# A change to a kernel

A Trainium2 kernel in raw Bass. Each change is traced through the code before it is run; then its result is given, and at the end why.

## The inputs

The reference program's inputs, by name, type and shape:

~~~text
x: float32 [16, 128, 256]
itok_B_0_6: int32 [16]
L0_cond_W: float32 [256, 256]
L0_cond_A: float32 [8, 16, 256]
L0_cond_Bm: float32 [8, 256, 16]
L0_cond_scalings: float32 [8]
L0_ffn_gate_w: float32 [32, 256]
L0_ffn_Wg: float32 [32, 256, 96]
L0_ffn_Wu: float32 [32, 256, 96]
L0_ffn_Wd: float32 [32, 96, 256]
L0_ffn_cWg: float32 [16, 256, 128]
L0_ffn_cWu: float32 [16, 256, 128]
L0_ffn_cWd: float32 [16, 128, 256]
~~~

## The kernel

This version passes the check below. Parts that the changes do not touch are left out, as marked.

~~~python
from contextlib import ExitStack
import concourse.bass as bass
from concourse import mybir
F32 = mybir.dt.float32
F32R = mybir.dt.float32r
F16 = mybir.dt.float16
BF16 = mybir.dt.bfloat16
I32 = mybir.dt.int32
U32 = mybir.dt.uint32
# ... lines 10 to 15 stand in the diff
SMALL_SCALE = 0.05
UNROLL = 4
SIGMOID_FLOOR = -87.4
def moe_kernel(nc, x_blocks, x_rows, adapter_index, cond_w, cond_a, cond_b, scalings, gate,
               large_up, small_up, large_down, small_down, cond_rank, out):
    GROUPS, _, KC, _ = x_blocks.shape
    BLOCKS = GROUPS * UNROLL
    D = KC * P
    TOKENS = BLOCKS * P
    EXPERTS = gate.shape[2]
    CHUNKS = small_down.shape[1]
    INTER = large_down.shape[0]
    CINTER = small_down.shape[0]
    HID = INTER + CINTER
    RANK = cond_rank
    ADAPTERS = P // RANK
    TILES = (TOKENS * TOP_K + EXPERTS * (P - 1)) // P
    ITERS = -(-TILES // UNROLL)
    SPLIT_FIRST = CHUNKS * 5 // 8
    POOL_SPLITS = SPLIT_FIRST - 4
    LAST = TILES - (ITERS - 1) * UNROLL
# ... lines 37 to 51 stand in the diff
        def sem(name):
            return ctx.enter_context(nc.semaphore(name))
        bank = [ctx.enter_context(nc.psum_tensor(f"bank{i}", [P, 512], F32)) for i in range(8)]
# ... lines 55 to 62 stand in the diff
        w_low = sb("w_low", [P, CHUNKS, KC, 2 * CINTER], F32R)
        with ExitStack() as early:
            def sb_early(name, shape, dt=F32):
                return early.enter_context(nc.sbuf_tensor(name, shape, dt))
# ... lines 67 to 78 left out
            index_c = sb_early("index_c", [P, BLOCKS])
            adapter_scale = sb_early("adapter_scale", [P, BLOCKS])
# ... lines 81 to 86 stand in the diff
            wanted = sb_early("wanted", [P, UNROLL, 8])
            chosen = sb_early("chosen", [P, EXPERTS, UNROLL], BF16)
            chosen_sum = sb_early("chosen_sum", [P, EXPERTS, UNROLL], BF16)
            chosen_before = sb_early("chosen_before", [P, GROUPS + 1, EXPERTS], BF16)
            keyed = sb_early("keyed", [P, UNROLL, EXPERTS])
            group_key = sb_early("group_key", [P, UNROLL, EXPERTS])
            top_key = sb_early("top_key", [P, UNROLL, 8])
            key_int = sb_early("key_int", [P, 2, UNROLL, TOP_K], I32)
        with ExitStack() as late:
            def sb_late(name, shape, dt=F32):
# ... lines 97 to 104 stand in the diff
            tile_end = sb_late("tile_end", [P, EXPERTS])
            slot_base = sb_late("slot_base", [P, EXPERTS])
            key = sb_late("key", [P, BLOCKS, EXPERTS])
            key_base = sb_late("key_base", [P, EXPERTS])
            top_slot = sb_late("top_slot", [P, BLOCKS, 8])
            slot_int = sb_late("slot_int", [P, 2, BLOCKS, TOP_K], I32)
# ... lines 111 to 132 stand in the diff
        tile_expert = sb("tile_expert", [P, 1])
# ... lines 134 to 144 stand in the diff
        silu_g = sb("silu_g", [P, 2, HID])
        hidden = sb("hidden", [P, 2, HID])
# ... lines 147 to 149 left out
        small_down_loaded = sem("small_down_loaded")
        small_up_loaded = sem("small_up_loaded")
# ... lines 152 to 158 stand in the diff
        constants_made = sem("constants_made")
        x_loaded = [sem(f"x_loaded{g}") for g in range(GROUPS)]
        xa_ready = sem("xa_ready")
        xa_scaled = sem("xa_scaled")
        hT_ready = sem("hT_ready")
# ... lines 164 to 181 stand in the diff
        counts_ready = sem("counts_ready")
        vec = sem("vec")
        tile_hots = sem("tile_hots")
        hots_used = sem("hots_used")
        table_ready = sem("table_ready")
        tile_expert_ready = sem("tile_expert_ready")
        expert_row_ready = sem("expert_row_ready")
        expert_table_ready = sem("expert_table_ready")
# ... lines 190 to 196 stand in the diff
        silu_ready = sem("silu_ready")
        hidden_ready = sem("hidden_ready")
        hiddenT_ready = sem("hiddenT_ready")
        hiddenT_copied = sem("hiddenT_copied")
# ... lines 201 to 208 stand in the diff
        positions = bank[6][:, 0:EXPERTS * UNROLL].rearrange("p (e u) -> p e u", u=UNROLL)
        def ahead(j, last, before_last):
            left = (LAST if last else UNROLL + LAST if before_last else COLUMNS) - j
            return left > 2
        block = ctx.enter_context(nc.Block())
        @block.sync
        def _(sp):
            def load_x(g):
                sp.dma_start(xT[:, g, :, :], x_blocks[g]).then_inc(x_loaded[g], 16)
            sp.dma_start(w_a[:, :, :], cond_a).then_inc(small_loaded, 16)
            load_x(0)
            sp.dma_start(w_cond[:, :, :], cond_w).then_inc(small_loaded, 16)
            sp.dma_start(index_sb[:, :], adapter_index).then_inc(small_loaded, 16)
            sp.dma_start(scaling_sb[:, :], scalings).then_inc(small_loaded, 16)
            sp.dma_start(w_b[:, :], cond_b).then_inc(small_loaded, 16)
            sp.dma_start(w_gate[:, :, :], gate).then_inc(small_loaded, 16)
# ... lines 225 to 263 stand in the diff
                      allow_small_or_imprecise_dtypes=True).then_inc(iotas_made, 1)
            pool.iota(iota_row[:, :], [[1, P]], base=0, channel_multiplier=0,
                      allow_small_or_imprecise_dtypes=True).then_inc(iotas_made, 1)
            pool.iota(iota_half[:, :], [[1, P]], base=0, channel_multiplier=0,
                      allow_small_or_imprecise_dtypes=True).then_inc(iotas_made, 1)
            pool.iota(token_value[:, :], [[P, BLOCKS]], base=1, channel_multiplier=1,
# ... lines 270 to 277 stand in the diff
            pool.memset(reset_e[:, :, 0:1], 0.0).then_inc(constants_made, 1)
            pool.memset(reset_b[:, :, 1:UNROLL], 1.0).then_inc(constants_made, 1)
            pool.memset(reset_b[:, :, 0:1], 0.0).then_inc(constants_made, 1)
# ... lines 281 to 286 stand in the diff
                for k in range(TOP_K - POOL_HOTS, TOP_K):
                    ins = pool.tensor_scalar(row_hot[:, b, k, :], iota_half[:, :], slot_row[:, b, k:k + 1],
                                             token_value[:, b:b + 1], ALU.is_equal, ALU.mult)
# ... lines 290 to 338 stand in the diff
            act.wait_ge(small_up_loaded, 16)
            act.wait_ge(rows_placed, GROUPS)
# ... lines 341 to 384 stand in the diff
            def chain(ins):
                steps[0] += 1
                ins.then_inc(vec, 1)
                dve.wait_ge(vec, steps[0])
            dve.wait_ge(iotas_made, 6)
# ... lines 390 to 403 left out
            def scale_xa(g):
                dve.wait_ge(xa_ready, g + 1)
                dve.tensor_tensor(xa[:, :, :], bank[0][:, :].rearrange("p (u t) -> p u t", u=UNROLL),
# ... lines 407 to 413 stand in the diff
                done = [0]
                def link(ins):
                    done[0] += 1
                    ins.then_inc(route_step, 1)
# ... lines 418 to 423 stand in the diff
                dve.sem_inc(vector_turns, 1)
                for j in range(UNROLL):
                    last = dve.max(top8[:, j, :], score[:, j, 0:EXPERTS])
                link(last)
                link(dve.tensor_copy(wanted[:, :, 0:TOP_K], top8[:, :, 0:TOP_K]))
                dve.sem_inc(vector_turns, 1)
# ... lines 430 to 437 stand in the diff
                                            flat(chosen[:, :, :]), 0.0, ALU.mult, ALU.add))
                dve.tensor_tensor(chosen_before[:, bass.ds(g + 1, 1), :].rearrange("p o e -> p (o e)"),
# ... lines 440 to 445 stand in the diff
                    done[0] += 1
                    ins.then_inc(place_step, 1)
                    dve.wait_ge(place_step, g * PLACE_STEPS + done[0])
                blocks = bass.ds(g * UNROLL, UNROLL)
                dve.wait_ge(positions_ready, g + 1)
# ... lines 451 to 457 stand in the diff
                dve.tensor_copy(key[:, blocks, :], group_key[:, :, :])
                link(last)
                link(dve.tensor_copy(key_int[:, 0, :, :], top_key[:, :, 0:TOP_K]))
                link(dve.tensor_scalar(key_int[:, 1, :, :], key_int[:, 0, :, :], P - 1, None, ALU.bitwise_and))
                dve.tensor_copy(slot_row[:, blocks, :], key_int[:, 1, :, :]).then_inc(rows_placed, 1)
                assert done[0] == PLACE_STEPS
                dve.wait_ge(rows_placed, g + 1)
                for j in range(UNROLL):
                    b = bass.ds(g * UNROLL + j, 1)
                    for k in range(TOP_K - POOL_HOTS):
                        ins = dve.tensor_scalar(row_hot[:, b, k, :].rearrange("p o t -> p (o t)"), iota_half[:, :],
                                                slot_row[:, b, k:k + 1].rearrange("p o k -> p (o k)"),
# ... lines 470 to 481 stand in the diff
            chain(dve.tensor_scalar(tiles_int[:, 1, :], tiles_int[:, 0, :], 7, None, ALU.arith_shift_right))
            chain(dve.tensor_copy(expert_tiles[:, :], tiles_int[:, 1, :]))
# ... lines 484 to 496 left out
            def make_tile_hots(r, first=False):
                for s in range(RING):
# ... lines 499 to 501 left out
                    dve.tensor_tensor(tile_hot[:, s, :, :],
                                      iota_half[:, 0:COLUMNS].unsqueeze(1).broadcast_to([P, TOP_K, COLUMNS]),
                                      slot_tile[:, b, :].rearrange("p o k -> p (o k)").unsqueeze(2)
                                      .broadcast_to([P, TOP_K, COLUMNS]), ALU.is_equal).then_inc(tile_hots, 1)
# ... lines 506 to 508 left out
            chain(dve.tensor_scalar(past[:, :], tile_end[:, :], part_index[:, 0:1], None, ALU.is_le))
# ... lines 510 to 519 stand in the diff
                    .then_inc(low_by_vector, 1)
# ... lines 521 to 523 left out
            row = bank[1][0:1, 0:COLUMNS + UNROLL].rearrange("p (i u) -> p i u", u=UNROLL)
            dve.tensor_copy(expert_table[0:1, :, 0:UNROLL], row[:, 0:ITERS, :])
# ... lines 526 to 542 stand in the diff
            for c in range(SPLIT_FIRST, CHUNKS):
                make_low(c)
            def split_low(t, j):
                dve.wait_ge(high_made, t + 1)
                dve.tensor_tensor(tileT_low[:, j % 2, :, :], tileT[:, j % 2, :, :],
                                  tileT_high[:, j % 2, :, :].bitcast(F32), ALU.subtract).then_inc(low_made, 1)
            def copy_tileT(t, j, first=False):
                dve.wait_ge(tileT_ready, t + 1)
# ... lines 551 to 554 left out
            def multiply(t, j, first=False):
# ... lines 556 to 558 left out
                dve.tensor_tensor(hidden[:, j % 2, :], silu_g[:, j % 2, :], bank[2 + j % 2][:, HID:2 * HID],
                                  ALU.mult).then_inc(hidden_ready, 1)
            def copy_hiddenT(t, j, first=False):
                dve.wait_ge(hiddenT_ready, t + 1)
                if not first:
# ... lines 564 to 570 stand in the diff
                    if ahead(j, last, before_last):
                        copy_tileT(t + 2, j + 2)
# ... lines 573 to 625 stand in the diff
            pe.wait_ge(constants_made, 11)
            def project_a(g):
                for c in range(KC):
                    last = pe.matmul(bank[0][:, :], w_a[:, c, :],
                                     xT[:, bass.ds(g, 1), c, :].rearrange("p o t -> p (o t)"),
                                     start=c == 0, stop=c == KC - 1)
                last.then_inc(xa_ready, 1)
            def dense(g):
                if g:
                    pe.wait_ge(hT_copied, KC * g)
# ... lines 636 to 640 left out
            def project_b(g):
                pe.wait_ge(xa_scaled, g + 1)
                for o in range(KC):
                    pe.matmul(bank[1 + o][:, :], w_b[:, o * P:(o + 1) * P],
                              xa[:, :, :].rearrange("p u t -> p (u t)"), start=False, stop=True)\
                        .then_inc(hT_ready, 1)
            def finish_group(g, first=False):
                pe.wait_ge(hT_copied, KC * (g + 1))
                for j in range(UNROLL):
# ... lines 650 to 653 left out
                    for c in range(KC):
# ... lines 655 to 661 stand in the diff
                last.then_inc(logits_ready, 1)
            def place(g):
                pe.wait_ge(chosen_ready, g + 1)
                if g:
                    pe.wait_ge(positions_read, g)
                pe.matmul(positions, ones[:, :],
                          chosen_before[:, g, :].unsqueeze(2).broadcast_to([P, EXPERTS, UNROLL]),
                          start=True, stop=False)
                pe.matmul(positions, ones[:, :], chosen_sum[:, :, :], start=False, stop=False)
                pe.matmul(positions, not_earlier[:, :], chosen[:, :, :], start=False, stop=True)\
                    .then_inc(positions_ready, 1)
# ... lines 673 to 684 left out
            place(GROUPS - 2)
            finish_group(GROUPS - 1)
# ... lines 687 to 694 stand in the diff
                for s in range(RING):
# ... lines 696 to 712 stand in the diff
                last.then_inc(tileT_ready, 1)
            def load_expert(t):
                _, experts = nc.values_load_multi_w_load_instructions(
                    expert_table[0:1, t // UNROLL, t % UNROLL:t % UNROLL + 1], engines=[PE_ENGINE],
                    min_val=0, max_val=EXPERTS - 1, skip_runtime_bounds_check_because="the table is clamped to it")
                return experts[0], experts[0] // 2
# ... lines 719 to 744 left out
            def down(t, expert):
# ... lines 746 to 748 left out
                if t >= 2:
                    pe.wait_ge(down_copied, t - 1)
# ... lines 751 to 755 left out
            pe.wait_ge(expert_table_ready, 1)
            now, coming = load_expert(0), load_expert(1)
            pe.wait_ge(small_down_scaled, 1)
            pe.wait_ge(weights_loaded, 16 * (BLOCKS + 1))
# ... lines 760 to 763 left out
            pe.wait_ge(low_by_vector, CHUNKS - POOL_SPLITS)
# ... lines 765 to 779 left out
def layout(x, itok, W, A, Bm, scalings, gate_w, Wg, Wu, Wd, cWg, cWu, cWd):
    import numpy as np
    blocks, rows, d = x.shape
    kc = d // P
    experts, rank = A.shape[0], A.shape[1]
    def split_rows(w):
        return w.reshape(kc, P, w.shape[-1]).transpose(1, 0, 2)
    def up(g, u):
        w = np.concatenate([g, u], axis=2)
# ... lines 789 to 795 stand in the diff
        "cond_b": Bm.transpose(0, 2, 1).reshape(experts * rank, d),
        "scalings": np.repeat(scalings, rank)[:, None],
# ... lines 798 to 819 left out
~~~

## The check

Each version is built for the chip and then run in the instruction-level simulator with its race detector on. The run must end, and the outputs must be finite and agree with the reference within bounds. A version can fail by a data race, a semaphore race, a deadlock, NaN or inf, wrong values, a read of memory that it has not written, or a refusal by the build. The simulator fills memory that was never written with NaN and refuses most reads of bytes that still belong to an earlier tile. The race detector takes semaphore waits and drains, with what follows from them, as order. Queue order serves between TensorE's matmuls and transposes, except in the row-tile case below; on another engine it does not order a compute instruction's write after an earlier compute instruction's read, whatever the distance. It also counts as data races, when nothing orders them, two engines on one PSUM bank and 32-partition quadrant, reads included; two matmuls from different row tiles of one tiling mode into one bank and quadrant; and two Pool instructions in which different Q7 cores both read or both write the same 16 partitions, the cores being counted from each operand's start partition. A wait on an engine's compute instruction covers its earlier compute instructions. Most reads of SBUF or PSUM bytes last written under another tensor's name are refused, padding included.

## Change 1, to the kernel above

~~~diff
--- before.py
+++ after.py
@@ -10,6 +10,7 @@
 ALU = mybir.AluOpType
 ACT = mybir.ActivationFunctionType
 PE_ENGINE = mybir.EngineType.PE
+ACT_ENGINE = mybir.EngineType.Activation
 AX_X = mybir.AxisListType.X
 P = 128
 TOP_K = 4
@@ -37,15 +38,19 @@
     COLUMNS = ITERS * UNROLL
     POOL_HOTS = 3
     RING = 4
+    ROW = D + EXPERTS
+    H_RING, H_AHEAD = 2 * UNROLL, UNROLL + 1
+    SUMS = 2
+    PIECES = 4
     KEY_STEP = 2 * TOKENS
     FILLER, TAKEN = -1.0, -2.0
     BLOCK_EXPERTS, BLOCK_CHUNKS = EXPERTS // BLOCKS, CHUNKS // BLOCKS
-    ROUTE_STEPS = 7
+    ROUTE_STEPS = 8
+    WEIGH_STEPS = 3
     PLACE_STEPS = 5
     assert KEY_STEP * (EXPERTS + 1) < 1 << 24 and EXPERTS == 2 * CHUNKS and COLUMNS <= P - UNROLL and CINTER == P
-    h_dram = nc.dram_tensor("h_rows", [TOKENS, D], F32).ap()
-    SPARE = 2 * UNROLL
-    y_dram = nc.dram_tensor("y_rows", [TOP_K * TOKENS + SPARE * P, D], F32).ap()
+    h_dram = nc.dram_tensor("h_rows", [TOKENS, ROW], F32).ap()
+    sum_dram = [nc.dram_tensor(f"sum{i}", [TOKENS + P, D], F32).ap() for i in range(SUMS)]
     with ExitStack() as ctx:
         def sb(name, shape, dt=F32):
             return ctx.enter_context(nc.sbuf_tensor(name, shape, dt))
@@ -55,8 +60,7 @@
         w_large_up = sb("w_large_up", [P, EXPERTS, KC, 2 * INTER])
         w_large_down = sb("w_large_down", [INTER, EXPERTS, D])
         w_small_down = sb("w_small_down", [P, CHUNKS, D])
-        BACK = CHUNKS * KC * 2 * CINTER // (TOP_K * D)
-        with nc.sbuf_tensor("y_back", [P, BACK, TOP_K, D], F32) as y_back:
+        with nc.sbuf_tensor("sum_back1", [P, BLOCKS * D], F32) as sum_back1:
             pass
         with nc.sbuf_tensor("w_small_up", [P, CHUNKS, KC, 2 * CINTER], F32) as w_small_up:
             pass
@@ -81,6 +85,11 @@
             xa = sb_early("xa", [P, UNROLL, P])
             hT = sb_early("hT", [P, KC, UNROLL, P])
             exp_neg = sb_early("exp_neg", [P, UNROLL, EXPERTS])
+            shifted = sb_early("shifted", [P, UNROLL, EXPERTS])
+            probs = sb_early("probs", [P, UNROLL, EXPERTS])
+            picked = sb_early("picked", [P, UNROLL, EXPERTS])
+            sums = sb_early("sums", [P, 3, UNROLL])
+            chosen_rows = sb_early("chosen_rows", [P, UNROLL, EXPERTS])
             score = sb_early("score", [P, UNROLL, EXPERTS + 8 - TOP_K])
             marked = sb_early("marked", [P, UNROLL, EXPERTS + 8 - TOP_K])
             top8 = sb_early("top8", [P, UNROLL, 8])
@@ -97,8 +106,8 @@
                 return late.enter_context(nc.sbuf_tensor(name, shape, dt))
             sb_late("place_of_early", [P, SPLIT_FIRST, KC, 2 * CINTER])
             iota_half = sb_late("iota_half", [P, P], F16)
-            empty_value = sb_late("empty_value", [P, COLUMNS])
-            zeros = sb_late("zeros", [P, TOP_K * COLUMNS], F16)
+            empty_value = sb_late("empty_value", [P, 1])
+            zeros = sb_late("zeros", [P, P], F16)
             expert_key = sb_late("expert_key", [P, EXPERTS])
             tiles_int = sb_late("tiles_int", [P, 2, EXPERTS], I32)
             expert_tiles = sb_late("expert_tiles", [P, EXPERTS])
@@ -111,22 +120,14 @@
             tile_hot = sb_late("tile_hot", [P, RING, TOP_K, COLUMNS], F16)
             past = sb_late("past", [P, EXPERTS])
             empty = sb_late("empty", [P, COLUMNS])
-            ranked = sb_late("ranked", [P, TOP_K, COLUMNS])
             target = sb_late("target", [P, COLUMNS])
         w_high = sb("w_high", [P, CHUNKS, KC, 2 * CINTER], F32R)
         with nc.sbuf_tensor("xT", [P, GROUPS, KC, UNROLL * P], F32) as xT:
             pass
-        with nc.sbuf_tensor("rank", [P, BLOCKS, EXPERTS], F32) as rank,\
-                nc.sbuf_tensor("picked", [P, BLOCKS, EXPERTS], F32) as picked:
-            pass
-        x_sb = sb("x_sb", [P, BLOCKS, D])
+        sum_back0 = sb("sum_back0", [P, BLOCKS * D])
         part_index = sb("part_index", [P, 1])
         identity = sb("identity", [P, P])
         reset_e = sb("reset_e", [P, UNROLL, EXPERTS])
-        chosen_rows = sb("chosen_rows", [P, BLOCKS, EXPERTS])
-        probs = sb("probs", [P, BLOCKS, EXPERTS])
-        sums = sb("sums", [P, 5, BLOCKS])
-        route_weight = sb("route_weight", [P, TOP_K, BLOCKS])
         slot_row = sb("slot_row", [P, BLOCKS, TOP_K])
         slot_tile = sb("slot_tile", [P, BLOCKS, TOP_K], F16)
         token_value = sb("token_value", [P, BLOCKS])
@@ -134,11 +135,13 @@
         expert_table = sb("expert_table", [1, ITERS, 2 * UNROLL], I32)
         scatter_table = sb("scatter_table", [P, COLUMNS], I32)
         gather_table = sb("gather_table", [P, COLUMNS], I32)
-        h_sb = sb("h_sb", [P, UNROLL, D])
-        y_sb = h_sb
+        with nc.sbuf_tensor("h_sb", [P, H_RING, ROW], F32) as h_sb:
+            pass
+        h_tile = sb("h_tile", [P, H_RING, ROW])
+        zero_rows = sb("zero_rows", [P, D])
         with nc.sbuf_tensor("row_hot", [P, BLOCKS, TOP_K, P], F16) as row_hot:
             pass
-        h_tile = sb("h_tile", [P, UNROLL, D])
+        y_sb = sb("y_sb", [P, UNROLL, D])
         tileT = sb("tileT", [P, 2, KC, P])
         tileT_high = sb("tileT_high", [P, 2, KC, P], F32R)
         tileT_low = sb("tileT_low", [P, 2, KC, P], F32R)
@@ -152,7 +155,9 @@
         w_high_made = sem("w_high_made")
         low_by_pool = sem("low_by_pool")
         low_by_vector = sem("low_by_vector")
-        weighed = sem("weighed")
+        zero_rows_made = sem("zero_rows_made")
+        sums_cleared = sem("sums_cleared")
+        pieces_loaded = [sem(f"pieces_loaded{n}") for n in range(PIECES)]
         high_made = sem("high_made")
         low_made = sem("low_made")
         iotas_made = sem("iotas_made")
@@ -164,18 +169,20 @@
         hT_copied = sem("hT_copied")
         rows_ready = sem("rows_ready")
         rows_copied = sem("rows_copied")
-        h_stored = [sem(f"h_stored{j}") for j in range(UNROLL)]
+        weights_put = sem("weights_put")
+        h_stored = [sem(f"h_stored{g}") for g in range(GROUPS)]
         logits_ready = sem("logits_ready")
         route_step = sem("route_step")
         clamped_ready = sem("clamped_ready")
-        logits_copied = sem("logits_copied")
         shifted_ready = sem("shifted_ready")
         exp_ready = sem("exp_ready")
         probs_ready = sem("probs_ready")
+        probs_read = sem("probs_read")
         chosen_ready = sem("chosen_ready")
         positions_ready = sem("positions_ready")
         positions_read = sem("positions_read")
         place_step = sem("place_step")
+        weigh_step = sem("weigh_step")
         rows_placed = sem("rows_placed")
         pool_row_hots = sem("pool_row_hots")
         vector_row_hots = sem("vector_row_hots")
@@ -190,7 +197,7 @@
         tables_written = sem("tables_written")
         small_down_scaled = sem("small_down_scaled")
         vector_turns = sem("vector_turns")
-        gathered = [sem(f"gathered{j}") for j in range(UNROLL)]
+        gathered = [sem(f"gathered{j}") for j in range(H_RING)]
         tileT_ready = sem("tileT_ready")
         tileT_copied = sem("tileT_copied")
         up_ready = sem("up_ready")
@@ -201,8 +208,6 @@
         down_ready = sem("down_ready")
         down_copied = sem("down_copied")
         scattered = [sem(f"scattered{j}") for j in range(UNROLL)]
-        x_rows_loaded = sem("x_rows_loaded")
-        y_loaded = [sem(f"y_loaded{j}") for j in range(BACK)]
         out_ready = sem("out_ready")
         out_stored = sem("out_stored")
         logits = bank[5][:, 0:UNROLL * EXPERTS].rearrange("p (u e) -> p u e", u=UNROLL)
@@ -225,39 +230,42 @@
             for g in range(1, GROUPS):
                 load_x(g)
             sp.dma_start(w_large_down[:, :, :], large_down).then_inc(weights_loaded, 16)
-            def store_h(b, j):
+            def store_h(b):
                 sp.wait_ge(rows_copied, b + 1)
-                sp.dma_start(h_dram[bass.ds(b * P, P), :], h_sb[:, j, :]).then_inc(h_stored[j], 16)
+                sp.wait_ge(weights_put, b // UNROLL + 1)
+                sp.dma_start(h_dram[b * P:(b + 1) * P, :], h_sb[:, b % H_RING, :]).then_inc(h_stored[b // UNROLL], 16)
             def load_weights(b):
                 e = bass.ds(b * BLOCK_EXPERTS, BLOCK_EXPERTS)
                 sp.dma_start(w_large_up[:, e], large_up[:, e]).then_inc(weights_loaded, 16)
                 c = bass.ds(b * BLOCK_CHUNKS, BLOCK_CHUNKS)
                 sp.dma_start(w_small_down[:, c], small_down[:, c]).then_inc(small_down_loaded, 16)
-            with sp.Fori(0, GROUPS) as g:
+            for g in range(GROUPS):
                 for j in range(UNROLL):
-                    b = g * UNROLL + j
-                    load_weights(b)
-                    store_h(b, j)
+                    load_weights(g * UNROLL + j)
+                for j in range(UNROLL):
+                    store_h(g * UNROLL + j)
             sp.dma_start(w_small_up[:, :, :, :], small_up).then_inc(small_up_loaded, 16)
-            sp.wait_ge(weighed, 1)
-            with sp.Fori(0, BLOCKS) as b:
-                sp.wait_ge(tileT_ready, b + 2 * UNROLL)
-                sp.dma_start(x_sb[:, bass.ds(b, 1), :], x_rows[:, bass.ds(b, 1), :]).then_inc(x_rows_loaded, 16)
+            sp.dma_start(sum_dram[0][0:TOKENS, :], x_rows).then_inc(sums_cleared, 16)
+            sp.wait_ge(zero_rows_made, 1)
+            for b in range(BLOCKS):
+                sp.dma_start(sum_dram[1][b * P:(b + 1) * P, :], zero_rows[:, :]).then_inc(sums_cleared, 16)
+            for n in range(SUMS):
+                sp.dma_start(sum_dram[n][TOKENS:, :], zero_rows[:, :]).then_inc(sums_cleared, 16)
             for j in range(UNROLL):
                 sp.wait_ge(scattered[j], 16 * (ITERS if j < LAST else ITERS - 1))
-            y_view = y_dram[0:TOP_K * TOKENS, :].rearrange("(k b p) d -> b p k d", k=TOP_K, p=P)
-            def load_y(b, j):
-                sp.dma_start(y_back[:, j, :, :], y_view[b]).then_inc(y_loaded[j], 16)
-            def store_out(b):
-                sp.wait_ge(out_ready, b + 1)
-                sp.dma_start(out[b], x_sb[:, b, :]).then_inc(out_stored, 16)
-            for j in range(BACK):
-                load_y(j, j)
-            for b in range(BLOCKS):
-                store_out(b)
-                if b + BACK < BLOCKS:
-                    load_y(b + BACK, b % BACK)
-            sp.wait_ge(out_stored, 16 * BLOCKS)
+            RUN = BLOCKS * D // PIECES
+            back = [sum_back0, sum_back1]
+            rows = [s[0:TOKENS, :].rearrange("(p i) d -> p (i d)", p=P) for s in sum_dram]
+            out_rows = out.rearrange("b p d -> (b p d)").rearrange("(p r) -> p r", p=P)
+            for n in range(PIECES):
+                for i in range(SUMS):
+                    sp.dma_start(back[i][:, n * RUN:(n + 1) * RUN], rows[i][:, n * RUN:(n + 1) * RUN])\
+                        .then_inc(pieces_loaded[n], 16)
+            for n in range(PIECES):
+                sp.wait_ge(out_ready, n + 1)
+                sp.dma_start(out_rows[:, n * RUN:(n + 1) * RUN], sum_back0[:, n * RUN:(n + 1) * RUN])\
+                    .then_inc(out_stored, 16)
+            sp.wait_ge(out_stored, 16 * PIECES)
         @block.gpsimd
         def _(pool):
             pool.iota(part_index[:, :], [[1, 1]], base=0, channel_multiplier=1,
@@ -270,8 +278,8 @@
                       allow_small_or_imprecise_dtypes=True).then_inc(iotas_made, 1)
             pool.iota(expert_key[:, :], [[KEY_STEP, EXPERTS]], base=KEY_STEP, channel_multiplier=0,
                       allow_small_or_imprecise_dtypes=True).then_inc(iotas_made, 1)
-            pool.iota(empty_value[:, :], [[0, COLUMNS // SPARE], [P, SPARE]], base=TOP_K * TOKENS + 1,
-                      channel_multiplier=1, allow_small_or_imprecise_dtypes=True).then_inc(iotas_made, 1)
+            pool.iota(empty_value[:, :], [[0, 1]], base=TOKENS + 1, channel_multiplier=1,
+                      allow_small_or_imprecise_dtypes=True).then_inc(iotas_made, 1)
             pool.memset(ones[:, :], 1.0).then_inc(constants_made, 1)
             pool.memset(zeros[:, :], 0.0).then_inc(constants_made, 1)
             pool.memset(reset_e[:, :, 1:EXPERTS], 1.0).then_inc(constants_made, 1)
@@ -281,6 +289,7 @@
             pool.memset(chosen_before[:, 0, :], 0.0).then_inc(constants_made, 1)
             pool.memset(score[:, :, EXPERTS:], FILLER).then_inc(constants_made, 1)
             pool.memset(wanted[:, :, TOP_K:], FILLER).then_inc(constants_made, 1)
+            pool.memset(zero_rows[:, :], 0.0).then_inc(zero_rows_made, 1)
             pool.wait_ge(iotas_made, 6)
             for b in range(BLOCKS):
                 pool.wait_ge(rows_placed, b // UNROLL + 1)
@@ -290,49 +299,54 @@
                 ins.then_inc(pool_row_hots, 1)
             def gather(t):
                 pool.indirect_dma_start(
-                    h_tile[:, t % UNROLL, :], None, h_dram[:, :],
+                    h_tile[:, t % H_RING, :], None, h_dram[:, :],
                     bass.IndirectOffsetOnAxis(gather_table[:, t:t + 1].bitcast(U32), 0))\
-                    .then_inc(gathered[t % UNROLL], 16)
+                    .then_inc(gathered[t % H_RING], 16)
             def scatter(t):
                 pool.indirect_dma_start(
-                    y_dram[:, :], bass.IndirectOffsetOnAxis(scatter_table[:, t:t + 1].bitcast(U32), 0),
-                    y_sb[:, t % UNROLL, :], None).then_inc(scattered[t % UNROLL], 16)
+                    sum_dram[t % SUMS][:, :], bass.IndirectOffsetOnAxis(scatter_table[:, t:t + 1].bitcast(U32), 0),
+                    y_sb[:, t % UNROLL, :], None, compute_op=ALU.add).then_inc(scattered[t % UNROLL], 16)
             for c in range(POOL_SPLITS):
                 pool.wait_ge(w_high_made, c + 1)
                 pool.tensor_tensor(w_low[:, c], w_small_up[:, c], w_high[:, c].bitcast(F32), ALU.subtract)\
                     .then_inc(low_by_pool, 1)
             pool.wait_ge(tables_written, 1)
-            for j in range(UNROLL):
-                pool.wait_ge(h_stored[j], 16 * GROUPS)
-            for t in range(UNROLL):
+            for g in range(GROUPS):
+                pool.wait_ge(h_stored[g], 16 * UNROLL)
+            for t in range(H_AHEAD):
                 gather(t)
+            pool.wait_ge(sums_cleared, 16 * (BLOCKS + 1 + SUMS))
             for t in range(TILES):
-                if t + UNROLL < TILES:
-                    pool.wait_ge(tileT_ready, t + 1)
-                    gather(t + UNROLL)
+                if t + H_AHEAD < TILES:
+                    n = t + H_AHEAD
+                    if n >= H_RING:
+                        pool.wait_ge(tileT_ready, n - H_RING + 1)
+                        pool.wait_ge(down_copied, n - H_RING + 1)
+                    gather(n)
                 pool.wait_ge(down_copied, t + 1)
+                if t >= SUMS:
+                    pool.wait_ge(scattered[(t - SUMS) % UNROLL], 16 * ((t - SUMS) // UNROLL + 1))
                 scatter(t)
         @block.scalar
         def _(act):
-            def cond_steps(g, first=False):
+            for g in range(GROUPS):
                 for c in range(KC):
                     act.wait_ge(hT_ready, g * KC + c + 1)
                     nc.scalar.activation(hT[:, c, :, :], bank[1 + c][:, :].rearrange("p (u t) -> p u t", u=UNROLL),
                                          ACT.Copy).then_inc(hT_copied, 1)
-                for j in range(UNROLL):
-                    act.wait_ge(rows_ready, g * UNROLL + j + 1)
-                    if not first:
-                        act.wait_ge(h_stored[j], g * 16)
-                    nc.scalar.activation(h_sb[:, j, :], bank[3 + j % 2][:, 0:D], ACT.Copy)\
+                for b in range(g * UNROLL, (g + 1) * UNROLL):
+                    act.wait_ge(rows_ready, b + 1)
+                    if b >= H_RING:
+                        act.wait_ge(h_stored[g - 2], 16 * UNROLL)
+                    nc.scalar.activation(h_sb[:, b % H_RING, 0:D], bank[3 + b % 2][:, 0:D], ACT.Copy)\
                         .then_inc(rows_copied, 1)
                 act.wait_ge(clamped_ready, g + 1)
                 nc.scalar.activation(exp_neg[:, :, :], exp_neg[:, :, :], ACT.Exp, scale=-1.0)\
                     .then_inc(exp_ready, 1)
-                nc.scalar.activation(probs[:, bass.ds(g * UNROLL, UNROLL), :], logits, ACT.Copy)\
-                    .then_inc(logits_copied, 1)
-            cond_steps(0, first=True)
-            with act.Fori(1, GROUPS) as g:
-                cond_steps(g)
+                act.wait_ge(shifted_ready, g + 1)
+                if g:
+                    act.wait_ge(probs_read, g)
+                nc.scalar.activation(probs[:, :, :], shifted[:, :, :], ACT.Exp).then_inc(probs_ready, 1)
             act.wait_ge(small_down_loaded, 16 * BLOCKS)
             nc.scalar.activation(w_small_down[:, :, :], w_small_down[:, :, :], ACT.Copy, scale=SMALL_SCALE)\
                 .then_inc(small_down_scaled, 1)
@@ -341,44 +355,43 @@
             act.wait_ge(counts_ready, 1)
             for c in range(SPLIT_FIRST):
                 nc.scalar.activation(w_high[:, c], w_small_up[:, c], ACT.Copy).then_inc(w_high_made, 1)
-            act.wait_ge(shifted_ready, 1)
-            nc.scalar.activation(probs[:, :, :], probs[:, :, :], ACT.Exp).then_inc(probs_ready, 1)
             act.wait_ge(tables_written, 1)
             act.wait_ge(expert_row_ready, 1)
             for c in range(SPLIT_FIRST, CHUNKS):
                 nc.scalar.activation(w_high[:, c], w_small_up[:, c], ACT.Copy).then_inc(w_high_made, 1)
-            def split_high(t, j):
+            def load_expert(t):
+                _, experts = nc.values_load_multi_w_load_instructions(
+                    expert_table[0:1, t // UNROLL, t % UNROLL:t % UNROLL + 1], engines=[ACT_ENGINE],
+                    min_val=0, max_val=EXPERTS - 1, skip_runtime_bounds_check_because="the table is clamped to it")
+                return experts[0]
+            def split_high(t):
                 act.wait_ge(tileT_copied, t + 1)
-                nc.scalar.activation(tileT_high[:, j % 2, :, :], tileT[:, j % 2, :, :], ACT.Copy)\
+                nc.scalar.activation(tileT_high[:, t % 2, :, :], tileT[:, t % 2, :, :], ACT.Copy)\
                     .then_inc(high_made, 1)
-            def silu(t, j, first=False):
+            def silu(t):
                 act.wait_ge(up_ready, t + 1)
-                if not first:
+                if t >= 2:
                     act.wait_ge(hidden_ready, t - 1)
-                nc.scalar.activation(silu_g[:, j % 2, :], bank[2 + j % 2][:, 0:HID], ACT.Silu)\
+                nc.scalar.activation(silu_g[:, t % 2, :], bank[2 + t % 2][:, 0:HID], ACT.Silu)\
                     .then_inc(silu_ready, 1)
-            def copy_y(t, j, i, first=False):
+            def copy_y(t, expert):
                 act.wait_ge(down_ready, t + 1)
-                if not first:
-                    act.wait_ge(scattered[j], 16 * i)
-                nc.scalar.activation(y_sb[:, j, :], bank[6 + j % 2][:, 0:D], ACT.Copy)\
-                    .then_inc(down_copied, 1)
-            def iteration(i, first=False, last=False, before_last=False):
-                for j in range(LAST if last else UNROLL):
-                    t = i * UNROLL + j
-                    if ahead(j, last, before_last):
-                        split_high(t + 2, j + 2)
-                    if not (last and j == LAST - 1):
-                        silu(t + 1, j + 1, first=first and j == 0)
-                    copy_y(t, j, i, first=first)
-            split_high(0, 0)
-            split_high(1, 1)
-            silu(0, 0, first=True)
-            iteration(0, first=True)
-            with act.Fori(1, ITERS - 2) as i:
-                iteration(i)
-            iteration(ITERS - 2, before_last=True)
-            iteration(ITERS - 1, last=True)
+                if t >= UNROLL:
+                    act.wait_ge(scattered[t % UNROLL], 16 * (t // UNROLL))
+                nc.scalar.activation(y_sb[:, t % UNROLL, :], bank[6 + t % 2][:, 0:D], ACT.Copy,
+                                     scale=h_tile[:, t % H_RING, bass.ds(expert + D, 1)]).then_inc(down_copied, 1)
+            act.wait_ge(expert_table_ready, 1)
+            split_high(0)
+            split_high(1)
+            silu(0)
+            for t in range(TILES):
+                expert = load_expert(t)
+                if t + 2 < TILES:
+                    split_high(t + 2)
+                if t + 1 < TILES:
+                    silu(t + 1)
+                act.wait_ge(gathered[t % H_RING], 16 * (t // H_RING + 1))
+                copy_y(t, expert)
         @block.vector
         def _(dve):
             steps = [0]
@@ -407,7 +420,7 @@
                                   adapter_scale[:, bass.ds(g * UNROLL, UNROLL)].unsqueeze(2)
                                   .broadcast_to([P, UNROLL, P]), ALU.mult).then_inc(xa_scaled, 1)
             def over_e(ap):
-                return ap.unsqueeze(2).broadcast_to([P, BLOCKS, EXPERTS])
+                return ap.unsqueeze(2).broadcast_to([P, UNROLL, EXPERTS])
             def flat(ap):
                 return ap.rearrange("p a b -> p (a b)")
             def route(g):
@@ -418,6 +431,11 @@
                     dve.wait_ge(route_step, g * ROUTE_STEPS + done[0])
                 dve.wait_ge(logits_ready, g + 1)
                 dve.tensor_scalar(exp_neg[:, :, :], logits, SIGMOID_FLOOR, None, ALU.max).then_inc(clamped_ready, 1)
+                link(dve.tensor_reduce(sums[:, 0, :], logits, axis=AX_X, op=ALU.max))
+                if g:
+                    dve.wait_ge(probs_ready, g)
+                dve.tensor_tensor(shifted[:, :, :], logits, over_e(sums[:, 0, :]), ALU.subtract)\
+                    .then_inc(shifted_ready, 1)
                 dve.wait_ge(exp_ready, g + 1)
                 link(dve.tensor_scalar(exp_neg[:, :, :], exp_neg[:, :, :], 1.0, None, ALU.add))
                 link(dve.reciprocal(score[:, :, 0:EXPERTS], exp_neg[:, :, :]))
@@ -430,8 +448,7 @@
                 for j in range(UNROLL):
                     last = dve.match_replace(marked[:, j, :], wanted[:, j, :], score[:, j, :], TAKEN)
                 link(last)
-                blocks = bass.ds(g * UNROLL, UNROLL)
-                dve.tensor_scalar(chosen_rows[:, blocks, :], marked[:, :, 0:EXPERTS], TAKEN, None, ALU.is_equal)
+                dve.tensor_scalar(chosen_rows[:, :, :], marked[:, :, 0:EXPERTS], TAKEN, None, ALU.is_equal)
                 link(dve.tensor_scalar(chosen[:, :, :].rearrange("p e u -> p u e"), marked[:, :, 0:EXPERTS],
                                        TAKEN, None, ALU.is_equal))
                 link(dve.tensor_tensor_scan(flat(chosen_sum[:, :, :]), flat(reset_b[:, :, :]),
@@ -440,6 +457,23 @@
                                   chosen_before[:, bass.ds(g, 1), :].rearrange("p o e -> p (o e)"),
                                   chosen_sum[:, :, UNROLL - 1], ALU.add).then_inc(chosen_ready, 1)
                 assert done[0] == ROUTE_STEPS
+            def weigh(g):
+                done = [0]
+                def link(ins):
+                    done[0] += 1
+                    ins.then_inc(weigh_step, 1)
+                    dve.wait_ge(weigh_step, g * WEIGH_STEPS + done[0])
+                dve.wait_ge(probs_ready, g + 1)
+                link(dve.tensor_tensor(picked[:, :, :], probs[:, :, :], chosen_rows[:, :, :], ALU.mult))
+                dve.sem_inc(probs_read, 1)
+                link(dve.tensor_reduce(sums[:, 1, :], picked[:, :, :], axis=AX_X, op=ALU.add))
+                link(dve.reciprocal(sums[:, 2, :], sums[:, 1, :]))
+                if g >= 2:
+                    dve.wait_ge(h_stored[g - 2], 16 * UNROLL)
+                half = g % 2 * UNROLL
+                dve.tensor_tensor(h_sb[:, half:half + UNROLL, D:ROW], picked[:, :, :],
+                                  over_e(sums[:, 2, :]), ALU.mult).then_inc(weights_put, 1)
+                assert done[0] == WEIGH_STEPS
             def place(g):
                 done = [0]
                 def link(ins):
@@ -451,7 +485,7 @@
                 ins = dve.tensor_tensor(keyed[:, :, :], positions.rearrange("p e u -> p u e"),
                                         expert_key[:, :].unsqueeze(1).broadcast_to([P, UNROLL, EXPERTS]), ALU.add)
                 link(ins)
-                link(dve.tensor_tensor(group_key[:, :, :], chosen_rows[:, blocks, :], keyed[:, :, :], ALU.mult))
+                link(dve.tensor_tensor(group_key[:, :, :], chosen_rows[:, :, :], keyed[:, :, :], ALU.mult))
                 dve.sem_inc(positions_read, 1)
                 for j in range(UNROLL):
                     last = dve.max(top_key[:, j, :], group_key[:, j, :])
@@ -470,12 +504,12 @@
                                                 token_value[:, b], ALU.is_equal, ALU.mult)
                     ins.then_inc(vector_row_hots, 1)
             scale_xa(0)
-            with dve.Fori(0, GROUPS - 1) as g:
-                scale_xa(g + 1)
+            for g in range(GROUPS):
+                if g + 1 < GROUPS:
+                    scale_xa(g + 1)
                 route(g)
+                weigh(g)
                 place(g)
-            route(GROUPS - 1)
-            place(GROUPS - 1)
             counts = bank[7][:, 0:EXPERTS]
             dve.wait_ge(counts_ready, 1)
             chain(dve.tensor_scalar(tiles_int[:, 0, :], counts, float(P - 1), None, ALU.add))
@@ -510,10 +544,6 @@
             chain(dve.tensor_reduce(tile_expert[:, :], past[:, :], axis=AX_X, op=ALU.add))
             dve.tensor_scalar(tile_expert[:, :], tile_expert[:, :], float(EXPERTS - 1), None, ALU.min)\
                 .then_inc(tile_expert_ready, 1)
-            dve.wait_ge(logits_copied, GROUPS)
-            chain(dve.tensor_reduce(sums[:, 4, :], probs[:, :, :], axis=AX_X, op=ALU.max))
-            dve.tensor_tensor(probs[:, :, :], probs[:, :, :], over_e(sums[:, 4, :]), ALU.subtract)\
-                .then_inc(shifted_ready, 1)
             def make_low(c):
                 dve.wait_ge(w_high_made, c + 1)
                 dve.tensor_tensor(w_low[:, c], w_small_up[:, c], w_high[:, c].bitcast(F32), ALU.subtract)\
@@ -526,17 +556,9 @@
             dve.tensor_copy(expert_table[0:1, :, UNROLL:UNROLL + 1], row[:, 1:ITERS + 1, 0:1])\
                 .then_inc(expert_table_ready, 1)
             dve.wait_ge(table_ready, 1)
-            tables = bank[0][:, 0:TOP_K * COLUMNS].rearrange("p (k t) -> p k t", k=TOP_K)
-            for k in range(TOP_K):
-                last = dve.tensor_scalar(ranked[:, k, :], tables[:, k, :], 0.0, float(k * TOKENS), ALU.is_gt,
-                                         ALU.mult)
-            chain(last)
-            chain(dve.tensor_tensor(ranked[:, :, :], ranked[:, :, :], tables, ALU.add))
-            chain(dve.tensor_reduce(target[:, :], ranked[:, :, :].rearrange("p k t -> p t k"), axis=AX_X,
-                                    op=ALU.add))
-            chain(dve.scalar_tensor_tensor(empty[:, :], target[:, :], 0.0, empty_value[:, :], ALU.is_equal,
-                                           ALU.mult))
-            chain(dve.scalar_tensor_tensor(target[:, :], target[:, :], -1.0, empty[:, :], ALU.add, ALU.add))
+            table = bank[0][:, 0:COLUMNS]
+            chain(dve.tensor_scalar(empty[:, :], table, 0.0, empty_value[:, 0:1], ALU.is_equal, ALU.mult))
+            chain(dve.scalar_tensor_tensor(target[:, :], table, -1.0, empty[:, :], ALU.add, ALU.add))
             chain(dve.tensor_copy(scatter_table[:, :], target[:, :]))
             dve.tensor_scalar(gather_table[:, :], scatter_table[:, :], TOKENS - 1, None, ALU.bitwise_and)\
                 .then_inc(tables_written, 1)
@@ -564,7 +586,7 @@
                     dve.wait_ge(down_ready, t - 1)
                 dve.tensor_copy(hiddenT[0:INTER, j % 2, 0, :], bank[4 + j % 2][0:INTER, 0:P])
                 dve.tensor_copy(hiddenT[:, j % 2, 1, :], bank[4 + j % 2][:, P:2 * P]).then_inc(hiddenT_copied, 1)
-            def iteration(i, first=False, last=False, before_last=False, beside=None):
+            def iteration(i, first=False, last=False, before_last=False):
                 for j in range(LAST if last else UNROLL):
                     t = i * UNROLL + j
                     copy_hiddenT(t, j, first=first and j < 2)
@@ -573,53 +595,22 @@
                         split_low(t + 2, j + 2)
                     if not (last and j == LAST - 1):
                         multiply(t + 1, j + 1, first=first and j == 0)
-                    if beside:
-                        beside(j)
-            def count_ranks(j):
-                if j < UNROLL - 1:
-                    return
-                for g in range(GROUPS):
-                    blocks = slice(g * UNROLL, (g + 1) * UNROLL)
-                    last = dve.tensor_tensor_scan(flat(rank[:, blocks, :]), flat(reset_e[:, :, :]),
-                                                  flat(chosen_rows[:, blocks, :]), 0.0, ALU.mult, ALU.add)
-                chain(last)
-                chain(dve.tensor_tensor(rank[:, :, :], rank[:, :, :], chosen_rows[:, :, :], ALU.mult))
-            def weigh(k):
-                if k == 0:
-                    dve.wait_ge(probs_ready, 1)
-                    chain(dve.tensor_reduce(sums[:, 0, :], probs[:, :, :], axis=AX_X, op=ALU.add))
-                    chain(dve.reciprocal(sums[:, 1, :], sums[:, 0, :]))
-                chain(dve.scalar_tensor_tensor(picked[:, :, :], rank[:, :, :], float(TOP_K - k), probs[:, :, :],
-                                               ALU.is_equal, ALU.mult))
-                chain(dve.tensor_reduce(route_weight[:, k, :], picked[:, :, :], axis=AX_X, op=ALU.add))
             copy_tileT(0, 0, first=True)
             split_low(0, 0)
             copy_tileT(1, 1, first=True)
             split_low(1, 1)
             multiply(0, 0, first=True)
-            iteration(0, first=True, beside=count_ranks)
-            iteration(1, beside=weigh)
-            over_k = [sums[:, n, :].unsqueeze(1).broadcast_to([P, TOP_K, BLOCKS]) for n in range(4)]
-            chain(dve.tensor_tensor(route_weight[:, :, :], route_weight[:, :, :], over_k[1], ALU.mult))
-            chain(dve.tensor_reduce(sums[:, 2, :], route_weight[:, :, :].rearrange("p k b -> p b k"),
-                                    axis=AX_X, op=ALU.add))
-            chain(dve.reciprocal(sums[:, 3, :], sums[:, 2, :]))
-            dve.tensor_tensor(route_weight[:, :, :], route_weight[:, :, :], over_k[3], ALU.mult).then_inc(weighed, 1)
-            with dve.Fori(2, ITERS - 2) as i:
+            iteration(0, first=True)
+            with dve.Fori(1, ITERS - 2) as i:
                 iteration(i)
             iteration(ITERS - 2, before_last=True)
             iteration(ITERS - 1, last=True)
-            dve.wait_ge(weighed, 1)
-            dve.wait_ge(x_rows_loaded, 16 * BLOCKS)
-            for b in range(BLOCKS):
-                j = b % BACK
-                dve.wait_ge(y_loaded[j], 16 * (b // BACK + 1))
-                for k in range(TOP_K):
-                    ins = dve.scalar_tensor_tensor(x_sb[:, b, :], y_back[:, j, k, :], route_weight[:, k, b:b + 1],
-                                                   x_sb[:, b, :], ALU.mult, ALU.add)
-                    if k < TOP_K - 1:
-                        chain(ins)
-                ins.then_inc(out_ready, 1)
+            RUN = BLOCKS * D // PIECES
+            for n in range(PIECES):
+                dve.wait_ge(pieces_loaded[n], 16 * SUMS)
+                run = slice(n * RUN, (n + 1) * RUN)
+                dve.tensor_tensor(sum_back0[:, run], sum_back0[:, run], sum_back1[:, run], ALU.add)\
+                    .then_inc(out_ready, 1)
         @block.tensor
         def _(pe):
             pe.wait_ge(small_loaded, 16 * 6)
@@ -655,7 +646,7 @@
                         last = pe.transpose(bank[3 + j % 2][:, c * P:(c + 1) * P], hT[:, c, j, :], identity[:, :])
                     last.then_inc(rows_ready, 1)
                     if j == 0 and not first:
-                        pe.wait_ge(logits_copied, g)
+                        pe.wait_ge(shifted_ready, g)
                     for c in range(KC):
                         last = pe.matmul(bank[5][:, j * EXPERTS:(j + 1) * EXPERTS], hT[:, c, j, :],
                                          w_gate[:, c, :], start=c == 0, stop=c == KC - 1)
@@ -687,8 +678,8 @@
             place(GROUPS - 1)
             pe.matmul(bank[7][:, 0:EXPERTS], ones[:, :], chosen_before[:, GROUPS, :], start=True, stop=True)\
                 .then_inc(counts_ready, 1)
-            tables = bank[0][:, 0:TOP_K * COLUMNS]
-            pe.matmul(tables, zeros[:, 0:P], zeros[:, :], start=True, stop=False)
+            table = bank[0][:, 0:COLUMNS]
+            pe.matmul(table, zeros[:, :], zeros[:, 0:COLUMNS], start=True, stop=False)
             with pe.Fori(0, BLOCKS // RING) as r:
                 pe.wait_ge(pool_row_hots, (r + 1) * RING)
                 pe.wait_ge(vector_row_hots, (r + 1) * RING)
@@ -696,17 +687,16 @@
                     b = r * RING + s
                     pe.wait_ge(tile_hots, b + 1)
                     for k in range(TOP_K):
-                        last = pe.matmul(tables[:, k * COLUMNS:(k + 1) * COLUMNS],
-                                         row_hot[:, bass.ds(b, 1), k, :].rearrange("p o t -> p (o t)"),
+                        last = pe.matmul(table, row_hot[:, bass.ds(b, 1), k, :].rearrange("p o t -> p (o t)"),
                                          tile_hot[:, s, k, :], start=False, stop=False)
                     last.then_inc(hots_used, 1)
-            pe.matmul(tables, zeros[:, 0:P], zeros[:, :], start=False, stop=True).then_inc(table_ready, 1)
+            pe.matmul(table, zeros[:, :], zeros[:, 0:COLUMNS], start=False, stop=True).then_inc(table_ready, 1)
             pe.wait_ge(tile_expert_ready, 1)
             pe.matmul(bank[1][0:1, 0:COLUMNS + UNROLL], tile_expert[:, 0:1], identity[:, 0:COLUMNS + UNROLL], start=True, stop=True)\
                 .then_inc(expert_row_ready, 1)
             def transpose_tile(t):
-                j = t % UNROLL
-                pe.wait_ge(gathered[j], (t // UNROLL + 1) * 16)
+                j = t % H_RING
+                pe.wait_ge(gathered[j], (t // H_RING + 1) * 16)
                 for c in range(KC):
                     last = pe.transpose(bank[t % 2][:, c * P:(c + 1) * P], h_tile[:, j, c * P:(c + 1) * P],
                                         identity[:, :])
@@ -789,7 +779,7 @@
         return w.reshape(w.shape[0], kc, P, w.shape[2]).transpose(2, 0, 1, 3)
     arrays = {
         "x_blocks": x.reshape(blocks // UNROLL, UNROLL * rows, kc, P).transpose(0, 3, 2, 1),
-        "x_rows": x.transpose(1, 0, 2),
+        "x_rows": x.reshape(blocks * rows, d),
         "adapter_index": np.broadcast_to(itok[None, :], (P, blocks)),
         "cond_w": split_rows(W.T),
         "cond_a": split_rows(A.reshape(experts * rank, d).T),
~~~

### Trace

1. Hunks in order.
 - Constants: `ROW`, `H_RING`, `H_AHEAD`, `SUMS`, `PIECES`; `ROUTE_STEPS` 7 to 8; `WEIGH_STEPS` 3.
 - DRAM: `h_dram` rows gain EXPERTS columns; `y_dram` becomes two `sum_dram`.
 - SBUF: `sum_back1` lies over `w_low`, `sum_back0` replaces `x_sb`, `h_sb` lies over `h_tile`. New are `zero_rows` and a separate `y_sb`; routing buffers move into the early region.
 - Semaphores: `h_stored` per group, `gathered` of 8, `probs_read`, `weigh_step`, `weights_put`, `sums_cleared`, `pieces_loaded`.
 - SP: unrolled stores, clearing of the sums, piecewise output. Pool: gathers five ahead, accumulating scatters. ACT: unrolled, softmax per group, expert load, weight as `scale` in `copy_y`.
 - DVE: per-group softmax and `weigh`, one table, final add. PE: waits `shifted_ready`, one table in bank 0. Layout: `x_rows` in token order.

2. Shapes. D = KC*P. Bank use (hT in `bank[1 + c]`, rows in `bank[3 + j % 2]`) suggests KC = 2 and D = 256. Taking 16 blocks and 32 experts as an example that fits the asserts: TILES = (8192+4064)//128 = 95, ITERS = 24, LAST = 3, ROW = 288, GROUPS = 4.

3. Space. `h_tile` 9216 + `zero_rows` 1024 + `y_sb` 4096 = 14336 bytes against 8192. Removed are `chosen_rows` 2048, `probs` 2048, `sums` 320 and `route_weight` 256. Net growth is about 1.5 KB. The full sum cannot be formed.

4. Do the early buffers outgrow `place_of_early` (SPLIT_FIRST = 10 chunks, 20480 bytes) and hit `iota_half`? Printed ones sum to about 10.3 KB; the new ones add 4*512+48 = 2096. Lines 67-78 are left out. Weights seen in the loads (`w_a` 1024, `w_cond` 2048, `w_b` 1024, `w_gate` 256) and small constants add about 6.1 KB, giving near 18.5 KB. No overflow shows.

5. Route and softmax. Links added: the max reduce, so 7+1 = 8. `weigh` has picked, reduce, reciprocal = 3. `shifted` is rewritten in group g after `wait_ge(probs_ready, g)`. `probs` is rewritten after `probs_read` reaches g, and that increment follows the link's wait on the reader. Does the reduce overwrite `sums[:, 0]` while the previous subtract reads it? Later links of route g-1 wait on later DVE instructions, which covers the subtract.

6. `chosen_rows` is now a single group. It is written in route(g), covered by the next link, read by `weigh` and by `place`'s `group_key` link, then rewritten in route(g+1). The assignment `blocks` removed from route is still set in `place`.

7. Bank 5: readers of `logits` are the DVE clamp, reduce and subtract. PE waits `shifted_ready >= g` before group g; the subtract is the last reader and its wait covers the other two. ACT no longer reads the bank, so the dropped `logits_copied` leaves nothing open.

8. Is there a cycle? DVE runs scale_xa(1), then route(0), which signals clamped and shifted before waiting for exp. ACT does Exp on clamped, then waits `shifted_ready 1`, then `probs_ready`. `weigh(0)` gives `weights_put` = 1, and SP stores group 0. ACT group 2 and weigh(2) need `h_stored[0]` = 64, which needs `rows_copied` 4 and `weights_put` 1. Both came earlier, so no cycle.

9. Ring of `h_sb`: block 8 reuses slot 0 after `h_stored[0]` 64, the full count of four DMAs. DVE has the same wait for its half. All 288 columns are written before the store.

10. `w_high[0..9]` lies over the early buffers. ACT waits `rows_placed` GROUPS, which comes after all `weigh` reads on DVE. ACT's own Exp on `shifted` reaches back through `probs_ready`, DVE and `rows_placed`. Ordered.

11. Tables. A slot holds one token, so summing the four k into one table leaves token+1. Full slot: target = token. Empty slot: TOKENS+1+p-1 = TOKENS+p, unique per partition and within TOKENS+P rows. The mask for the gather gives p, in range. Bank 0 is read by DVE before `tables_written`; tile 0's transpose needs `gathered`, which comes later. `empty_value` is overwritten by w_high chunks only after `tables_written`. Six iotas still match `iotas_made` 6.

12. Gathers: `h_tile` shares bytes with `h_sb`; pool waits 64 on every `h_stored[g]`. For t=0..4 no slot is reused. In the loop t=3 gives n=8, waiting `tileT_ready` 1 and `down_copied` 1, covering PE's read and ACT's scale read of slot 0. At t=89, n=94, the waits are 87. PE and ACT both wait `gathered` at 16*(t//8+1), and the next increment on that semaphore follows both.

13. Scatters accumulate. The Trainium skill, on DMA, says a concurrent accumulate loses writes and repeated indices within one DMA lose addends. Within a tile there is one expert, hence distinct tokens. Tile t and t-2 share a sum: `wait_ge(scattered[(t - SUMS) % UNROLL], 16 * ((t - SUMS) // UNROLL + 1))`. For t=2 that is scattered[0] ≥ 16; t=5, scattered[3] ≥ 16; t=94, scattered[0] (t-2=92) ≥ 384. Each is the full count. Clearing: 1 + 16 + 2 = 19 DMAs against `16 * (BLOCKS + 1 + SUMS)` = 304. Matches, spare rows included.

14. `copy_y`: `scale` at column D+expert, at most 287 of 288. Is a register-offset `[P, 1]` operand legal? The ScalarE page allows a per-partition pointer scale, and DVE in the passing code used such operands inside Fori; for ACT the Trainium skill does not say. The register load waits `expert_table_ready`. `y_sb` slots wait `scattered[t % 4] >= 16*(t//4)`. `y_sb` lies over `row_hot`, whose PE reads ended before `table_ready`, far ahead of `down_ready` 1.

15. ACT order: split_high(t+2), silu(t+1), copy_y(t), with the old threshold `hidden_ready t-1` from t=2. Pool has issued gather t+5 before it waits on down_copied t+1, so the lookahead by two is fed. The DVE Fori now starts at 1, whose body with `first=False` is what static `iteration(1)` was.

16. Ending. SP waits scattered 384,384,384,368: 24,24,24,23 scatters, right for 95. `sum_back1` over `w_low` and `sum_back0` over `xT` are loaded after every PE read. Each `pieces_loaded[n]` reaches 32 for two DMAs. Row p*16+i of the sums maps to flat (p r) of `out`, the same token order as `x.reshape(blocks * rows, d)`. x enters once through `sum_dram[0]`.

17. Values: picked/sum(picked) equals the old double normalisation. Filler rows carry finite weights and go to spare rows.

18. Weighing: no printed line yields a fault. The riskiest new access is the accumulating scatter into a shared sum, closed by the `scattered[(t - SUMS) % UNROLL]` wait. Residual doubt lies in the early region's left-out lines and the dynamic scale operand. The forecast is that the version passes.

Verdict before the run: it passes the check (chance of passing: 83 in 100).

### Result

The version passed the check. It also gave the right result on a Trainium2 chip.

## Why change 1 passed

A near version failed with a semaphore race:

~~~text
SemaphoreRace: Activation (I-1417) waits for semaphore $128 h_stored0 >= 16, which can be met by SP (I-152) (incremented it to 16) and also by SP (I-264) (incremented it to 32): on hardware the wait may pass after either.
~~~

From that version to this one (the hunks that bear on the fault; 6 others are left out):

~~~diff
--- before.py
+++ after.py
@@ -171,5 +171,5 @@
         rows_copied = sem("rows_copied")
         weights_put = sem("weights_put")
-        h_stored = [sem(f"h_stored{j}") for j in range(UNROLL)]
+        h_stored = [sem(f"h_stored{g}") for g in range(GROUPS)]
         logits_ready = sem("logits_ready")
         route_step = sem("route_step")
@@ -231,9 +231,8 @@
                 load_x(g)
             sp.dma_start(w_large_down[:, :, :], large_down).then_inc(weights_loaded, 16)
-            def store_h(g, half, j):
-                b = (g * 2 + half) * UNROLL + j
+            def store_h(b):
                 sp.wait_ge(rows_copied, b + 1)
-                sp.wait_ge(weights_put, g * 2 + half + 1)
-                sp.dma_start(h_dram[bass.ds(b * P, P), :], h_sb[:, half * UNROLL + j, :]).then_inc(h_stored[j], 16)
+                sp.wait_ge(weights_put, b // UNROLL + 1)
+                sp.dma_start(h_dram[b * P:(b + 1) * P, :], h_sb[:, b % H_RING, :]).then_inc(h_stored[b // UNROLL], 16)
             def load_weights(b):
                 e = bass.ds(b * BLOCK_EXPERTS, BLOCK_EXPERTS)
@@ -241,10 +240,9 @@
                 c = bass.ds(b * BLOCK_CHUNKS, BLOCK_CHUNKS)
                 sp.dma_start(w_small_down[:, c], small_down[:, c]).then_inc(small_down_loaded, 16)
-            with sp.Fori(0, GROUPS // 2) as g:
-                for half in range(2):
-                    for j in range(UNROLL):
-                        load_weights((g * 2 + half) * UNROLL + j)
-                    for j in range(UNROLL):
-                        store_h(g, half, j)
+            for g in range(GROUPS):
+                for j in range(UNROLL):
+                    load_weights(g * UNROLL + j)
+                for j in range(UNROLL):
+                    store_h(g * UNROLL + j)
             sp.dma_start(w_small_up[:, :, :, :], small_up).then_inc(small_up_loaded, 16)
             sp.dma_start(sum_dram[0][0:TOKENS, :], x_rows).then_inc(sums_cleared, 16)
@@ -314,6 +312,6 @@
                     .then_inc(low_by_pool, 1)
             pool.wait_ge(tables_written, 1)
-            for j in range(UNROLL):
-                pool.wait_ge(h_stored[j], 16 * GROUPS)
+            for g in range(GROUPS):
+                pool.wait_ge(h_stored[g], 16 * UNROLL)
             for t in range(H_AHEAD):
                 gather(t)
@@ -332,27 +330,22 @@
         @block.scalar
         def _(act):
-            def cond_steps(g, half, first=False):
+            for g in range(GROUPS):
                 for c in range(KC):
-                    act.wait_ge(hT_ready, (g * 2 + half) * KC + c + 1)
+                    act.wait_ge(hT_ready, g * KC + c + 1)
                     nc.scalar.activation(hT[:, c, :, :], bank[1 + c][:, :].rearrange("p (u t) -> p u t", u=UNROLL),
                                          ACT.Copy).then_inc(hT_copied, 1)
-                for j in range(UNROLL):
-                    act.wait_ge(rows_ready, (g * 2 + half) * UNROLL + j + 1)
-                    if not first:
-                        act.wait_ge(h_stored[j], (g * 2 + half - 1) * 16)
-                    nc.scalar.activation(h_sb[:, half * UNROLL + j, 0:D], bank[3 + j % 2][:, 0:D], ACT.Copy)\
+                for b in range(g * UNROLL, (g + 1) * UNROLL):
+                    act.wait_ge(rows_ready, b + 1)
+                    if b >= H_RING:
+                        act.wait_ge(h_stored[g - 2], 16 * UNROLL)
+                    nc.scalar.activation(h_sb[:, b % H_RING, 0:D], bank[3 + b % 2][:, 0:D], ACT.Copy)\
                         .then_inc(rows_copied, 1)
-                act.wait_ge(clamped_ready, g * 2 + half + 1)
+                act.wait_ge(clamped_ready, g + 1)
                 nc.scalar.activation(exp_neg[:, :, :], exp_neg[:, :, :], ACT.Exp, scale=-1.0)\
                     .then_inc(exp_ready, 1)
-                act.wait_ge(shifted_ready, g * 2 + half + 1)
-                if not (first and half == 0):
-                    act.wait_ge(probs_read, g * 2 + half)
+                act.wait_ge(shifted_ready, g + 1)
+                if g:
+                    act.wait_ge(probs_read, g)
                 nc.scalar.activation(probs[:, :, :], shifted[:, :, :], ACT.Exp).then_inc(probs_ready, 1)
-            for half in range(2):
-                cond_steps(0, half, first=True)
-            with act.Fori(1, GROUPS // 2) as g:
-                for half in range(2):
-                    cond_steps(g, half)
             act.wait_ge(small_down_loaded, 16 * BLOCKS)
             nc.scalar.activation(w_small_down[:, :, :], w_small_down[:, :, :], ACT.Copy, scale=SMALL_SCALE)\
@@ -476,8 +469,8 @@
                 link(dve.tensor_reduce(sums[:, 1, :], picked[:, :, :], axis=AX_X, op=ALU.add))
                 link(dve.reciprocal(sums[:, 2, :], sums[:, 1, :]))
-                if not first:
-                    for j in range(UNROLL):
-                        dve.wait_ge(h_stored[j], (g - 1) * 16)
-                dve.tensor_tensor(h_sb[:, half * UNROLL:(half + 1) * UNROLL, D:ROW], picked[:, :, :],
+                if g >= 2:
+                    dve.wait_ge(h_stored[g - 2], 16 * UNROLL)
+                half = g % 2 * UNROLL
+                dve.tensor_tensor(h_sb[:, half:half + UNROLL, D:ROW], picked[:, :, :],
                                   over_e(sums[:, 2, :]), ALU.mult).then_inc(weights_put, 1)
                 assert done[0] == WEIGH_STEPS
~~~

The easiest place to break is reuse of the `h_sb` ring. ACT rewrites slot `b % H_RING` from block 8 on, and DVE rewrites the weight columns from group 2 on, while SP stores may still be reading. The line `act.wait_ge(h_stored[g - 2], 16 * UNROLL)` and its DVE twin wait for 64. That is the whole sum of the four stores that ever increment that group's semaphore, so no other increment can meet the wait.

The near version kept one semaphore per `j` and waited for `(g * 2 + half - 1) * 16`. At `g` = 1, `half` = 0, `j` = 0 that is 16. Blocks 0 and 4 both store under `h_stored[0]`. With eight slots, nothing holds block 4's store until block 0's has landed. The message names exactly this: I-152 to 16, I-264 to 32, and a wait for 16.

The Trainium skill's DMA page gives the same rule for the chip: two DMAs in flight on one semaphore can fill the count before the first has landed.

In the kernel before the change the ring had four slots. `act.wait_ge(h_stored[j], g * 16)` came before each copy from group 1 on, and `rows_copied` before each store, so one store per semaphore was in flight.

The near version's `zero_rows` among the late buffers is a separate matter that the message does not name.

The trace in hindsight. The forecast was right. Step 9 decided it: the wait is for 64, the full count of four DMAs. It could have added that no other store uses that semaphore. Recounted and correct: 8 route links, 3 weigh links, 19 clearing DMAs for 304, gather waits of 1 and 87, scatter waits of 16, 16 and 384, final waits of 384 and 368, net growth of 1472 bytes.

Step 2 inferred the sizes. Step 4 rested on left-out early buffers and step 3 on an unformed total; the pass settles both for the sizes run. It also settles step 14's doubt about a register-offset `scale` on ACT, in the simulator and by the chip result.

To carry over. When a ring of DMA buffers is deepened while its completion semaphores stay at the old count, check whether two DMAs can be in flight on one semaphore. A wait for the full total of everything that increments that semaphore is safe; a wait for a partial count is safe only where each increment that it does not count is ordered after the wait or after the increments that it counts.
